# A change to a kernel

A Trainium2 kernel in raw Bass. Each change is traced through the code before it is run; then its result is given, and at the end why.

## The inputs

From the reference program:

~~~python
kernel_name = 'mk_adj_ffn_d1_adj_r2_8a59fe'
~~~

The reference program's inputs, by name, type and shape:

~~~text
x: float32 [8, 2048, 128]
adj: float32 [2048, 2048]
L0_gnn_W: float32 [128, 128]
L0_ffn_router_w: float32 [8, 128]
L0_ffn_w1: float32 [8, 128, 128]
L0_ffn_b1: float32 [8, 128]
L0_ffn_w2: float32 [8, 128, 128]
L0_ffn_b2: float32 [8, 128]
~~~

## The kernel

This version passes the check below. Parts that the changes do not touch are left out, as marked.

~~~python
import concourse.bass as bass
from concourse import mybir
from contextlib import ExitStack
FP32 = mybir.dt.float32
FP32R = mybir.dt.float32r
ALU = mybir.AluOpType
ACT = mybir.ActivationFunctionType
AX = mybir.AxisListType
P = 128
class Plan:
    pass
def wait(eng, semaphore, n):
    if not isinstance(n, int) or n > 0:
        eng.wait_ge(semaphore, n)
def block(m, k):
    return 16 * k + m if k < 8 else 16 * m + k - 120
def gnn_moe_kernel(nc, x, adj, gnn_w, router_w, w1, b1, w2, b2, out):
    B, N, D = x.shape
    E = router_w.shape[0]
    MB = N // P
    CW = 512
    Q = CW // P
    U = 2 * MB
    v = Plan()
    v.x, v.adj, v.gnn_w, v.router_w, v.w1, v.b1, v.w2, v.b2, v.out = x, adj, gnn_w, router_w, w1, b1, w2, b2, out
    v.B, v.N, v.D, v.E, v.MB, v.CW, v.Q, v.U = B, N, D, E, MB, CW, Q, U
    v.EPS = 1e-5
    assert D == P and MB == 16 and B == 2 * Q and E == 8
    v.s_dram = nc.dram_tensor("s_scratch", (MB, P, 2, MB, P), FP32, kind="Internal").ap()
    v.z_dram = nc.dram_tensor("z_scratch", (U, P, 2, CW), FP32, kind="Internal").ap()
    v.c_dram = nc.dram_tensor("c_scratch", (U, 3 * E, CW), FP32, kind="Internal").ap()
    v.res_dram = nc.dram_tensor("res_scratch", (U, P, CW), FP32, kind="Internal").ap()
# ... lines 33 to 37 left out
    with ctx:
        limit = nc.sbuf_usable_end
        cursor = [nc.sbuf_base]
        def sb(name, shape, dt, at=None):
            c = cursor if at is None else at
            size = 4
            for n in shape[1:]:
                size *= n
            c[0] = (c[0] + 63) // 64 * 64
            t = nc.alloc_sbuf_tensor_at(name, shape, dt, offset=c[0])
            c[0] += size
            return t
        def sem(name):
            return ctx.enter_context(nc.semaphore(name))
        v.banks = [ctx.enter_context(nc.psum_tensor(f"bank{i}", [P, 512], FP32)) for i in range(8)]
# ... lines 53 to 81 left out
        for i, start in enumerate((y0_at, misc, stage_at[1])):
# ... lines 83 to 85 left out
            ends[i] = at[0]
        assert ends[0] <= y0_at + (MB // 2) * CW * 4 and ends[2] <= stage_at[1] + 2 * N * 4
        setup_at = [ends[1]]
        v.col_sum = sb("col_sum", [P, MB, P], FP32, setup_at)
        v.deg_low = sb("deg_low", [P, MB, Q], FP32, setup_at)
        v.deg_row = sb("deg_row", [P, MB], FP32, setup_at)
        v.deg_raw = sb("deg_raw", [P, MB], FP32, setup_at)
        v.deg_none = sb("deg_none", [P, MB], FP32, setup_at)
        v.deg_safe = sb("deg_safe", [P, MB], FP32, setup_at)
        at = [setup_at[0]]
        v.x_raw = [sb(f"x_raw{i}", [P, Q, P], FP32, at) for i in range(2)]
        early = [stage_at[0]]
        v.x_raw += [sb(f"x_raw{i}", [P, Q, P], FP32, early) for i in (2, 3)]
        v.x_t = [sb(f"x_t{i}", [P, CW], FP32, at) for i in range(2)]
        v.x_stats = sb("x_stats", [P, Q, 6], FP32, at)
        v.x_mv = sb("x_mv", [P, Q, 3], FP32, at)
        v.x_var = sb("x_var", [P, U, Q], FP32, at)
        v.x_rstd = sb("x_rstd", [P, U, Q], FP32, at)
        v.y_scale = sb("y_scale", [P, MB, Q], FP32, at)
        assert at[0] <= limit, at
        late = at[0]
        at = [misc]
        v.x_res = sb("x_res", [P, Q, P], FP32, at)
        v.x1 = sb("x1", [P, Q, P], FP32, at)
        v.z = sb("z", [P, Q, P], FP32, at)
        v.res = sb("res", [P, Q, P], FP32, at)
        v.z_t = sb("z_t", [P, CW], FP32, at)
        v.z_hl = sb("z_hl", [P, 2, CW], FP32R, at)
        v.stats = sb("stats", [P, Q, 6], FP32, at)
        v.mv = sb("mv", [P, Q, 2], FP32, at)
        v.var_eps = sb("var_eps", [P, Q], FP32, at)
        v.rstd = sb("rstd", [P, Q], FP32, at)
        T = v.T = 4 * Q
        v.logits = sb("logits", [P, T, E], FP32, at)
        assert at[0] <= setup_at[0], at
        at = [at[0]]
        v.same = sb("same", [P, T, E], FP32, at)
        v.key = sb("key", [P, T, E], FP32, at)
        v.is_1st = sb("is_1st", [P, T, E], FP32, at)
        v.others = sb("others", [P, T, E], FP32, at)
        v.is_2nd = sb("is_2nd", [P, T, E], FP32, at)
        v.shifted = sb("shifted", [P, T, E], FP32, at)
        v.expo = sb("expo", [P, T, E], FP32, at)
        v.picked = sb("picked", [P, T, E], FP32, at)
        v.top = sb("top", [P, T], FP32, at)
        v.top_key = sb("top_key", [P, T], FP32, at)
        v.sum_all = sb("sum_all", [P, T], FP32, at)
        v.sum_top = sb("sum_top", [P, T], FP32, at)
        v.guarded = sb("guarded", [P, T], FP32, at)
        v.inv_top = sb("inv_top", [P, T], FP32, at)
        v.gate_parts = sb("gate_parts", [P, T, 32], FP32, at)
        assert at[0] <= setup_at[0], (at, setup_at)
        at = [late]
        v.gate_x = sb("gate_x", [P, T, 32], FP32, at)
        assert at[0] <= limit, (at, limit)
        at = [y0_at]
        v.w1_hi = sb("w1_hi", [P, E, P], FP32R, at)
        v.w1_lo = sb("w1_lo", [P, E, P], FP32R, at)
        v.w2_hi = sb("w2_hi", [P, E, P], FP32R, at)
# ... lines 145 to 156 left out
        R = v.R = 4
        at = [tri_at]
# ... lines 159 to 166 left out
            def _(sp):
                setup.sync(sp)
                graph.sync(sp)
                experts.sync(sp)
            @block_.gpsimd
            def _(pool):
                setup.gpsimd(pool)
                graph.gpsimd(pool)
                experts.gpsimd(pool)
            @block_.tensor
            def _(pe):
                setup.tensor(pe)
                graph.tensor(pe)
                experts.tensor(pe)
            @block_.scalar
            def _(act):
                setup.scalar(act)
                graph.scalar(act)
                experts.scalar(act)
            @block_.vector
            def _(dve):
                setup.vector(dve)
                graph.vector(dve)
                experts.vector(dve)
def project_program(nc, sem, v):
    Q, CW, MB = v.Q, v.CW, v.MB
# ... lines 193 to 206 left out
    KEPT_RAW = pr.KEPT_RAW = 4
# ... lines 208 to 210 left out
    def place(k):
        return (0, MB - 1 - k) if k < MB else (1, k - MB)
    def slot(k):
        return k % 4 if k < MB else k % 2
    def loads_until(k):
        return 16 * (k // 4 + 1) if k < MB else 16 * (MB // 4 + (k - MB) // 2 + 1)
    def load(sp, k):
        h, m = place(k)
        free = k - 3 if k < MB else k - 1
        wait(sp, xt_turned, free)
        wait(sp, x_mv_done, free)
        sp.dma_start(v.x_raw[slot(k)][:, :, :], v.x_units[h, m]).then_inc(x_in[slot(k)], 16)
    def average_w(pe):
        pe.matmul(ps_p[1][:, 0:P], v.mean_of[:, :], v.gnn_w_sb[:, :], start=True, stop=True).then_inc(w_mean_done, 1)
    def centre_w(dve):
        dve.wait_ge(w_mean_done, 1)
        dve.tensor_tensor(out=v.gnn_w_sb[:, :], in0=v.gnn_w_sb[:, :], in1=ps_p[1][:, 0:P],
                          op=ALU.subtract).then_inc(w_centred, 1)
    def statistics(dve, k):
        raw = v.x_raw[slot(k)]
        dve.wait_ge(x_in[slot(k)], loads_until(k))
        for q in range(Q):
            dve.bn_stats(out=v.x_stats[:, q, :], in_=raw[:, q, :])
        dve.drain()
        for q in range(Q):
            last = dve.bn_aggr(out=v.x_mv[:, q, 0:2], in_=v.x_stats[:, q, :])
        last.then_inc(x_mv_done, 1)
        dve.wait_ge(x_mv_done, k + 1)
        dve.tensor_reduce(out=v.x_var[:, k, :], in_=v.x_mv[:, :, 1:3], axis=AX.X, op=ALU.add).then_inc(x_var_done, 1)
    def invert(pool, ks):
        a, b = ks[0], ks[-1] + 1
        pool.wait_ge(x_var_done, b)
        pool.tensor_tensor(out=v.x_rstd[:, a:b, :].rearrange("p k q -> p (k q)"),
                           in0=v.x_var[:, a:b, :].rearrange("p k q -> p (k q)"), in1=v.neg_half[:, 0:Q * (b - a)],
                           op=ALU.pow).then_inc(x_rstd_done, b - a)
    def scale_kept(pool, k):
        _, m = place(k)
        pool.wait_ge(x_rstd_done, k + 1)
        pool.wait_ge(hw_kept, k + 1)
        hw = v.hw0[:, m, :].rearrange("p (q f) -> p q f", f=P)
        pool.tensor_tensor(out=hw, in0=hw, in1=v.x_rstd[:, k, :, None].to_broadcast([P, Q, P]),
                           op=ALU.mult).then_inc(hw_scaled, 1)
    def wait_scaled(eng, k):
        eng.wait_ge(hw_scaled, min(k + 1, KEPT_RAW))
        if k >= KEPT_RAW:
            eng.wait_ge(hw_kept, k + 1)
    def scale_by_d(pool, k):
        _, m = place(k)
        pool.wait_ge(x_rstd_done, k + 1)
        pool.tensor_scalar(v.y_scale[:, m, :], v.x_rstd[:, k, :], v.d_inv[:, m:m + 1], None,
                           ALU.mult).then_inc(y_scale_done, 1)
    def turn_x(pe, k):
        pe.wait_ge(x_in[slot(k)], loads_until(k))
        wait(pe, xt_copied, k)
        for q in range(Q):
            last = pe.transpose(ps_x[:, q * P:(q + 1) * P], v.x_raw[slot(k)][:, q, :], v.ident[:, :])
        last.then_inc(xt_turned, 1)
    def copy_x(act, k):
        act.wait_ge(xt_turned, k + 1)
        wait(act, hw_done, k - 1)
        act.activation(v.x_t[k % 2][:, :], ps_x[:, :], ACT.Copy).then_inc(xt_copied, 1)
# ... lines 272 to 285 left out
    def keep(act, k):
        _, m = place(k)
        act.wait_ge(hw_done, k + 1)
        if k < KEPT_RAW:
            act.activation(v.hw0[:, m, :], ps_p[k][:, :], ACT.Copy).then_inc(hw_kept, 1)
        else:
            act.wait_ge(x_rstd_done, k + 1)
            for q in range(Q):
                last = act.activation(v.hw0[:, m, q * P:(q + 1) * P], ps_p[k][:, q * P:(q + 1) * P], ACT.Identity,
                                      scale=v.x_rstd[:, k, q:q + 1])
            last.then_inc(hw_kept, 1)
    def scale(dve, k):
        _, m = place(k)
        staged = MB - 1 - (128 - 8 * m) // 17
        dve.wait_ge(v.st.hi_made, v.st.ops_before[staged + 1])
        dve.wait_ge(v.st.s_turned, v.st.groups_before[staged + 1])
        dve.wait_ge(v.st.lo_made, v.st.ops_before[staged + 1])
        dve.wait_ge(hw_done, k + 1)
        dve.wait_ge(y_scale_done, m + 1)
        dve.tensor_tensor(out=v.y1_whole[m][:, :].rearrange("p (q f) -> p q f", f=P),
                          in0=ps_p[k][:, :].rearrange("p (q f) -> p q f", f=P),
                          in1=v.y_scale[:, m, :, None].to_broadcast([P, Q, P]), op=ALU.mult).then_inc(y1_made, 1)
    def high(act, k):
        _, m = place(k)
        act.wait_ge(y1_made, m + 1)
        act.activation(v.y1[m][:, 0, :], v.y1_whole[m][:, :], ACT.Copy).then_inc(y1_hi_done, 1)
    def low(dve, k):
        _, m = place(k)
        dve.wait_ge(y1_hi_done, m + 1)
        dve.tensor_tensor(out=v.y1[m][:, 1, :], in0=v.y1_whole[m][:, :],
                          in1=v.y1[m][:, 0, :].bitcast(FP32), op=ALU.subtract).then_inc(y1_lo_done, 1)
    pr.load, pr.average_w, pr.centre_w, pr.statistics, pr.invert = load, average_w, centre_w, statistics, invert
    pr.scale_kept, pr.scale_by_d, pr.turn_x, pr.copy_x, pr.project = scale_kept, scale_by_d, turn_x, copy_x, project
    pr.keep, pr.scale, pr.high, pr.low, pr.wait_scaled = keep, scale, high, low, wait_scaled
    return pr
def stage_program(nc, sem, v):
    MB, Q = v.MB, v.Q
# ... lines 323 to 330 left out
    def column(u):
        return MB - 1 - u
    def n_groups(u):
        return (column(u) + Q - 1) // Q
# ... lines 335 to 337 left out
    def direct(u):
        n = column(u)
        if n < 8:
            return v.s_tri[:, 17 * n:16 * n + 16, :]
        return v.s_tri[:, 17 * n - 120:16 * 15 + n - 120 + 1:16, :]
    def diagonal(dve, u):
        n = column(u)
        dve.wait_ge(v.deg_step, v.deg_steps_until(n))
        b = block(n, n)
        dve.scalar_tensor_tensor(out=v.s_tri[:, b, :], in0=v.ident[:, :], scalar=v.deg_neg[:, n:n + 1],
                                 in1=v.s_tri[:, b, :], op0=ALU.mult, op1=ALU.add).then_inc(diag_done, 1)
    def high_direct(act, u):
        n = column(u)
        act.wait_ge(diag_done, u + 1)
        if u == 1:
            act.wait_ge(v.summed, v.all_groups)
        wait(act, st.acc_done, u - 1)
        wait(act, st.stage_out[u % 2], 16 * (u // 2))
        act.activation(v.stage[u % 2][:, 0, n:MB, :], direct(u), ACT.Copy).then_inc(hi_made, 1)
    def low_direct(dve, u):
        n = column(u)
        dve.wait_ge(hi_made, st.ops_before[u] + 1)
        dve.tensor_tensor(out=v.stage[u % 2][:, 1, n:MB, :], in0=direct(u),
                          in1=v.stage[u % 2][:, 0, n:MB, :].bitcast(FP32), op=ALU.subtract).then_inc(lo_made, 1)
    def turn_group(pe, u, g):
        n, G = column(u), st.groups_before[u] + g
        if G >= 2:
            pe.wait_ge(lo_made, ops_with[G - 2])
        for m in range(Q * g, min(Q * g + Q, n)):
            i = m - Q * g
            last = pe.transpose(ps_t[G % 2][:, i * P:(i + 1) * P], v.s_tri[:, block(n, m), :], v.ident[:, :])
        last.then_inc(s_turned, 1)
    def high_group(act, u, g):
        n, G = column(u), st.groups_before[u] + g
        a, b = Q * g, min(Q * g + Q, n)
        act.wait_ge(s_turned, G + 1)
        act.activation(v.stage[u % 2][:, 0, a:b, :].rearrange("p m f -> p (m f)"), ps_t[G % 2][:, 0:(b - a) * P],
                       ACT.Copy).then_inc(hi_made, 1)
    def low_group(dve, u, g):
        n, G = column(u), st.groups_before[u] + g
        a, b = Q * g, min(Q * g + Q, n)
        dve.wait_ge(hi_made, ops_with[G])
        dve.tensor_tensor(out=v.stage[u % 2][:, 1, a:b, :].rearrange("p m f -> p (m f)"),
                          in0=ps_t[G % 2][:, 0:(b - a) * P],
                          in1=v.stage[u % 2][:, 0, a:b, :].rearrange("p m f -> p (m f)").bitcast(FP32),
                          op=ALU.subtract).then_inc(lo_made, 1)
    st.n_groups, st.diagonal, st.high_direct, st.low_direct = n_groups, diagonal, high_direct, low_direct
    st.turn_group, st.high_group, st.low_group = turn_group, high_group, low_group
    return st
def setup_stage(nc, sem, v):
    E, MB, CW, Q, N = v.E, v.MB, v.CW, v.Q, v.N
# ... lines 389 to 405 left out
    ROWS = list(range(MB - 1, -1, -1))
    SET = [r % 3 if r < 8 else 3 + (r - 8) % 6 for r in range(MB)]
    HALVES = [(2, 0), (2, 1), (0, 0), (0, 1), (1, 0), (1, 1)]
    FREED_BY = [None, None, None, 0, 1, 2, 3, 4, 5, 5, 6, 6, 7, 7, 8, 9]
    low = low + [v.low[i][:, h * N // 2:(h + 1) * N // 2] for i, h in HALVES]
    up = up + [v.up[i][:, h * MB // 2:h * MB // 2 + MB // 2 - 1, :] for i, h in HALVES]
    PARTS = [(8, 16), (3, 8), (0, 3)]
    STEPS = 5
    LAST = 5
    EARLY_AT = ((15, 14), (13, 12))
    EARLY = 4
    SECOND_AT = (7, 5, 3, 0)
    JOBS = [2, 2, 2, 2, 1, 1, 1, 1, 1, 1, 1, 1, 0, 0, 0, 0]
# ... lines 419 to 421 left out
    def n_groups(j):
        return j // Q + 1
    first_group = [sum(n_groups(j) for j in ROWS[:r]) for r in range(MB + 1)]
    v.all_groups = first_group[MB]
    def until_row(j):
        return first_group[MB - j]
    def part_of(n):
        return [a <= n < b for a, b in PARTS].index(True)
# ... lines 430 to 433 left out
    def jobs(r):
        return range(job_first[r], job_first[r + 1]) if 0 <= r < MB else range(0)
    def row_part(j, a, b):
        if a < 8:
            return s_tri[:, 16 * a + j:16 * (b - 1) + j + 1:16, :]
        return s_tri[:, 16 * j + a - 120:16 * j + b - 120, :]
    def sync(sp):
        for r, j in enumerate(ROWS):
            s = SET[r]
            for k in jobs(r):
                pr.load(sp, k)
            if r >= 3:
                sp.wait_ge(summed, first_group[FREED_BY[r] + 1])
            sp.dma_start(low[s][:, 0:(j + 1) * P], v.adj[j * P:(j + 1) * P, 0:(j + 1) * P]).then_inc(low_in[s], 16)
            if j:
                sp.dma_start(up[s][:, 0:j, :],
                             v.adj[0:j * P, j * P:(j + 1) * P].rearrange("(i p) n -> p i n", p=P)).then_inc(up_in[s], 16)
    def gpsimd(pool):
        pool.memset(ident[:, :], 0.0).then_inc(consts_made, 1)
        pool.memset(v.one_col[:, :], 1.0).then_inc(consts_made, 1)
        pool.memset(v.mean_of[:, :], 1.0 / P).then_inc(consts_made, 1)
        pool.memset(v.neg_half[:, :], -0.5).then_inc(consts_made, 1)
        pool.memset(v.col_sum[:, MB - 1, :], 0.0).then_inc(consts_made, 1)
        for e in range(E):
            pool.memset(v.rev_iota[:, :, e:e + 1], float(E - e)).then_inc(consts_made, 1)
        pool.wait_ge(consts_made, 5 + E)
        pool.affine_select(out=ident[:, :], in_=ident[:, :], compare_op=ALU.not_equal, fill=1.0,
                           base=0, pattern=[[-1, P]], channel_multiplier=1).then_inc(consts_made, 1)
        def add_columns(j):
            pool.wait_ge(relued, until_row(j))
            wait(pool, col_added, 14 - j)
            for a, b in ((0, min(j, 8)), (8, j)):
                if b > a:
                    into, row = v.col_sum[:, a:b, :], row_part(j, a, b)
                    if j == MB - 2:
                        last = pool.tensor_copy(into, row)
                    else:
                        last = pool.tensor_tensor(out=into, in0=into, in1=row, op=ALU.add)
            last.then_inc(col_added, 1)
        def root(p):
            a, b = PARTS[p]
            pool.wait_ge(deg_step, STEPS * p + 4)
            pool.tensor_tensor(out=v.d_inv[:, a:b], in0=v.deg_safe[:, a:b], in1=v.neg_half[:, a:b],
                               op=ALU.pow).then_inc(d_ready, 1)
        for r, j in enumerate(ROWS):
            if r < 4:
                pr.invert(pool, jobs(r))
            for k in jobs(r - 1):
                if k < pr.KEPT_RAW:
                    pr.scale_kept(pool, k)
            if 4 <= r < 12:
                pr.invert(pool, jobs(r))
            if LAST <= j <= MB - 2:
                add_columns(j)
            if r == 10:
                root(0)
            if r == 14:
                root(1)
        root(2)
    def scalar(act):
# ... lines 494 to 497 left out
        def relu(r, j, g):
            n = first_group[r] + g
            act.wait_ge(summed, n + 1)
            row = row_part(j, Q * g, min(Q * g + Q, j + 1))
            act.activation(row, row, ACT.Relu, accum_out=v.deg_low[:, j, g:g + 1]).then_inc(relued, 1)
        def y_high(m):
            act.wait_ge(d_ready, part_of(m) + 1)
            pr.wait_scaled(act, MB - 1 - m)
            if m < 8:
                act.wait_ge(summed, first_group[12])
            act.activation(v.y0_hi[:, m, :], v.hw0[:, m, :], ACT.Identity,
                           scale=v.d_inv[:, m:m + 1]).then_inc(y_hi_done, 1)
        act.wait_ge(zeroed, 1)
        for r, j in enumerate(ROWS):
# ... lines 512 to 592 left out
    def vector(dve):
# ... lines 594 to 596 left out
        def add(r, j, g):
            n = first_group[r] + g
            s = SET[r]
            dve.wait_ge(turned, n + 1)
            a, b = Q * g, min(Q * g + Q, j + 1)
            dve.tensor_tensor(out=row_part(j, a, b),
                              in0=ps_a[n % 3][:, 0:(b - a) * P].rearrange("p (a f) -> p a f", f=P),
                              in1=low[s][:, a * P:b * P].rearrange("p (a f) -> p a f", f=P),
                              op=ALU.add).then_inc(summed, 1)
        def degrees(p):
# ... lines 607 to 616 left out
            dve.scalar_tensor_tensor(out=v.deg_safe[:, a:b], in0=v.deg_raw[:, a:b], scalar=0.5, in1=v.deg_none[:, a:b],
                                     op0=ALU.mult, op1=ALU.add).then_inc(deg_step, 1)
            dve.wait_ge(deg_step, first + 4)
            dve.tensor_scalar(v.deg_neg[:, a:b], v.deg_safe[:, a:b], -2.0, None, ALU.mult).then_inc(deg_step, 1)
        def outward():
            dve.wait_ge(d_ready, len(PARTS))
            dve.tensor_scalar(v.d_out[:, :], v.d_inv[:, :], -0.5, None, ALU.mult).then_inc(d_out_made, 1)
        def y_low(m):
            dve.wait_ge(y_hi_done, MB - m)
            dve.scalar_tensor_tensor(out=v.y0_lo[:, m, :], in0=v.hw0[:, m, :], scalar=v.d_inv[:, m:m + 1],
                                     in1=v.y0_hi[:, m, :].bitcast(FP32), op0=ALU.mult,
                                     op1=ALU.subtract).then_inc(y_lo_done, 1)
        pr.centre_w(dve)
        for r, j in enumerate(ROWS):
# ... lines 631 to 649 left out
        degrees(2)
        for m in range(MB - 1 - EARLY, -1, -1):
            y_low(m)
            if m == 10:
                st.diagonal(dve, 1)
                st.low_direct(dve, 1)
            if m in SECOND_AT:
                st.low_group(dve, 1, SECOND_AT.index(m))
            if m == 3:
                outward()
    stage = Plan()
    stage.sync, stage.gpsimd, stage.tensor, stage.scalar, stage.vector = sync, gpsimd, tensor, scalar, vector
    return stage
def graph_stage(nc, sem, v):
    B, E, MB, CW, Q, U, T = v.B, v.E, v.MB, v.CW, v.Q, v.U, v.T
    ident, pr, st = v.ident, v.pr, v.st
    acc = [v.banks[0], v.banks[1]]
    ps_z, ps_r = v.banks[6], v.banks[7]
    acc_done = st.acc_done
    stage_in = [sem(f"stage_in{i}") for i in range(2)]
    evicted = sem("evicted")
    x_res_in = sem("x_res_in")
    x1_done = sem("x1_done")
    mv_done = sem("mv_done")
    var_done = sem("var_done")
    rstd_done = sem("rstd_done")
    z_done = sem("z_done")
    res_done = sem("res_done")
    zt_done = sem("zt_done")
    z_t_done = sem("z_t_done")
    z_hi_done = sem("z_hi_done")
    z_lo_done = sem("z_lo_done")
    logits_done = sem("logits_done")
    logits_copied = sem("logits_copied")
    route_step = sem("route_step")
    shift_done = sem("shift_done")
    exp_done = sem("exp_done")
    gate_done = sem("gate_done")
    gate_turned = sem("gate_turned")
    pad_made = sem("pad_made")
    res_out = [sem(f"res_out{h}") for h in range(2)]
    z_out = [sem(f"z_out{h}") for h in range(2)]
    gate_out = [sem(f"gate_out{h}") for h in range(2)]
    gate_last = sem("gate_last")
    v.acc_done = acc_done
    v.half_stores = [[(res_out[h], 16 * MB), (z_out[h], 16 * MB), (gate_out[h], 16 * MB - 64 * h)]
                     for h in range(2)]
    v.half_stores[1].append((gate_last, 64))
    STEPS_A, STEPS_B = 11, 6
    STEPS = STEPS_A + STEPS_B
    def half(u):
        return u // MB
    def node_block(u):
        return MB - 1 - u if u < MB else u - MB
    def unit(u):
        return MB * half(u) + node_block(u)
    def jobs(u):
        return [MB + 2 * (u - 8), MB + 2 * (u - 8) + 1] if 8 <= u < MB else []
    def slot(u):
        return 3 - u % 4 if u < MB else u % 4
    def store_gates(eng, batch):
        eng.wait_ge(gate_turned, batch + 1)
        w = min(unit(4 * batch), unit(4 * batch + 3))
        rows = v.c_dram[w:w + 4].rearrange("w e (g c) -> g e w c", g=4)
        for g in range(4):
            eng.dma_start(rows[g], v.gate_x[32 * g:32 * g + 3 * E, :, :].rearrange(
                "e (w q) t -> e w (q t)", q=Q)).then_inc(gate_last if batch == U // 4 - 1 else gate_out[half(4 * batch)], 16)
    def landed(eng, sems, u):
        if u > MB:
            eng.wait_ge(sems[1], 16 * (u - MB))
        elif u > 0:
            eng.wait_ge(sems[0], 16 * u)
    def sync(sp):
        def store_stage(u):
            sp.wait_ge(st.lo_made, st.ops_before[u + 1])
            sp.dma_start(v.s_dram[node_block(u)], v.stage[u % 2][:, :, :, :].bitcast(FP32)).then_inc(st.stage_out[u % 2], 16)
        def load_stage(n):
            s = (n + 1) % 2
            sp.wait_ge(acc_done, MB + n - 1)
            if n == 2:
                for i in range(2):
                    sp.wait_ge(st.stage_out[i], 16 * 7)
            sp.dma_start(v.stage[s][:, :, :, :].bitcast(FP32), v.s_dram[n]).then_inc(stage_in[s], 16)
        def load_x(u):
            wait(sp, x1_done, u)
            sp.dma_start(v.x_res[:, :, :], v.x_units[half(u), node_block(u)]).then_inc(x_res_in, 16)
        def store_unit(u):
            sp.wait_ge(res_done, u + 1)
            sp.dma_start(v.res_dram[unit(u)], v.res[:, :, :].rearrange("p q f -> p (q f)")).then_inc(res_out[half(u)], 16)
            sp.wait_ge(z_hi_done, u + 1)
            sp.wait_ge(z_lo_done, u + 1)
            sp.dma_start(v.z_dram[unit(u)], v.z_hl[:, :, :].bitcast(FP32)).then_inc(z_out[half(u)], 16)
        v.store_unit, v.store_gates = store_unit, store_gates
        sp.wait_ge(v.summed, v.all_groups)
        for u in range(U):
            if MB < u + 1 < U and node_block(u + 1) >= 2:
                load_stage(node_block(u + 1))
            if u < MB - 2:
# ... lines 748 to 754 left out
            if u == MB + 7:
                v.place_b2_low(sp)
            if u >= 7 and u % 4 == 3:
                store_gates(sp, (u - 7) // 4)
            if u == U - 2:
# ... lines 760 to 762 left out
    def tensor(pe):
        def turn_z(u):
            pe.wait_ge(z_done, u + 1)
            wait(pe, z_t_done, u)
            for q in range(Q):
                last = pe.transpose(ps_z[:, q * P:(q + 1) * P], v.z[:, q, :], ident[:, :])
            last.then_inc(zt_done, 1)
        def route(u):
            pe.wait_ge(z_t_done, u + 1)
            wait(pe, logits_copied, u)
            for q in range(Q):
                last = pe.matmul(ps_r[:, q * E:(q + 1) * E], v.z_t[:, q * P:(q + 1) * P], v.rwt_sb[:, :],
                                 start=True, stop=True)
            last.then_inc(logits_done, 1)
        def between(u, i):
            ks = jobs(u)
            groups = range(st.n_groups(u + 1)) if u + 1 < MB else range(0)
            if i == 2:
                if ks:
                    pr.turn_x(pe, ks[0])
                for g in groups[0:2] if u else ():
                    st.turn_group(pe, u + 1, g)
            if u == 0 and i in (4, 7, 11, 14):
                st.turn_group(pe, 1, (4, 7, 11, 14).index(i))
            if ks and i == 6:
                pr.project(pe, ks[0])
                pr.turn_x(pe, ks[1])
            if ks and i == 9:
                pr.project(pe, ks[1])
            if i == 12:
                if u:
                    turn_z(u - 1)
                for g in groups[2:4] if u else ():
                    st.turn_group(pe, u + 1, g)
            if u and i == 15:
                route(u - 1)
        pe.wait_ge(v.relued, v.all_groups)
# ... lines 800 to 807 left out
                if node_block(u) >= 2:
                    pe.wait_ge(stage_in[s], 16 * (node_block(u) // 2))
                order = range(MB)
            wait(pe, evicted, u - 1)
            out = acc[u % 2]
            for i, m in enumerate(order):
                if u == 0:
                    pe.wait_ge(v.y_lo_done, MB - m)
                if u == MB:
                    pe.wait_ge(pr.y1_lo_done, m + 1)
                y_hi, y_lo = (v.y0_hi[:, m, :], v.y0_lo[:, m, :]) if h == 0 else (v.y1[m][:, 0, :], v.y1[m][:, 1, :])
                s_hi, s_lo = v.stage[s][:, 0, m, :], v.stage[s][:, 1, m, :]
                pe.matmul(out[:, :], s_hi, y_hi, start=(i == 0), stop=False)
                pe.matmul(out[:, :], s_hi, y_lo, start=False, stop=False)
                last = pe.matmul(out[:, :], s_lo, y_hi, start=False, stop=(i == MB - 1))
                if i == MB - 1:
                    last.then_inc(acc_done, 1)
                between(u, i + 1)
        v.tail_tensor = {7: [(turn_z, U - 1)], 10: [(route, U - 1)]}
    def scalar(act):
        def evict(u):
            act.wait_ge(acc_done, u + 1)
            wait(act, res_done, u)
            n = node_block(u)
            act.activation(v.x1[:, :, :].rearrange("p q f -> p (q f)"), acc[u % 2][:, :], ACT.Relu,
                           scale=v.d_out[:, n:n + 1]).then_inc(evicted, 1)
        def copy_z(u):
            act.wait_ge(zt_done, u + 1)
            wait(act, logits_done, u)
            wait(act, z_lo_done, u)
            act.activation(v.z_t[:, :], ps_z[:, :], ACT.Copy).then_inc(z_t_done, 1)
            landed(act, z_out, u)
            act.wait_ge(z_t_done, u + 1)
            act.activation(v.by_group(v.z_hl[:, 0, :]), v.by_tile(v.z_t[:, :]), ACT.Copy).then_inc(z_hi_done, 1)
        def exps(batch):
            act.wait_ge(shift_done, batch + 1)
            act.activation(v.expo[:, :, :], v.shifted[:, :, :], ACT.Exp).then_inc(exp_done, 1)
        def store_last(u):
            act.wait_ge(res_done, u + 1)
            act.dma_start(v.res_dram[unit(u)], v.res[:, :, :].rearrange("p q f -> p (q f)")).then_inc(res_out[1], 16)
            act.wait_ge(z_hi_done, u + 1)
            act.wait_ge(z_lo_done, u + 1)
            act.dma_start(v.z_dram[unit(u)], v.z_hl[:, :, :].bitcast(FP32)).then_inc(z_out[1], 16)
        act.wait_ge(v.d_out_made, 1)
        for u in range(U):
            ahead = u + 1 < MB
            ks = jobs(u)
            if u:
                evict(u - 1)
            if ahead and u:
                st.high_direct(act, u + 1)
            for g in range(4):
                if ks and g < 2:
                    pr.copy_x(act, ks[g])
                if ks and g >= 2:
                    pr.high(act, ks[g - 2])
                if u and ahead and g < st.n_groups(u + 1):
                    st.high_group(act, u + 1, g)
            if u:
                copy_z(u - 1)
            if u >= 5 and u % 4 == 1:
                exps((u - 5) // 4)
            if u == MB + 5:
                v.weights_high(act)
        evict(U - 1)
        v.tail_scalar = {8: [(copy_z, U - 1)], 12: [(store_last, U - 1)], 17: [(exps, 7)]}
    def gpsimd(pool):
        def finish_unit(u):
            pool.wait_ge(var_done, u + 1)
            pool.tensor_tensor(out=v.rstd[:, :], in0=v.var_eps[:, :], in1=v.neg_half[:, 0:Q],
                               op=ALU.pow).then_inc(rstd_done, 1)
            pool.wait_ge(rstd_done, u + 1)
            wait(pool, zt_done, u)
            for q in range(Q):
                last = pool.tensor_scalar(v.z[:, q, :], v.x1[:, q, :], v.mv[:, q, 0:1], v.rstd[:, q:q + 1],
                                          ALU.subtract, ALU.mult)
            last.then_inc(z_done, 1)
            pool.wait_ge(z_done, u + 1)
            landed(pool, res_out, u)
            pool.tensor_tensor(out=v.res[:, :, :], in0=v.x1[:, :, :], in1=v.z[:, :, :], op=ALU.add).then_inc(res_done, 1)
        pool.wait_ge(v.summed, v.all_groups)
        pool.memset(v.gate_parts[:, :, 3 * E:], 0.0).then_inc(pad_made, 1)
        for u in range(U):
            if u:
                finish_unit(u - 1)
            if jobs(u + 1):
                pr.invert(pool, jobs(u + 1))
                for k in jobs(u + 1):
                    pr.scale_by_d(pool, k)
            if u == MB + 4:
                pool.wait_ge(acc_done, MB)
                v.zero_rows(pool)
            if u == MB + 5:
                v.weights_low(pool)
        finish_unit(U - 1)
    def vector(dve):
        def mid(u):
            dve.wait_ge(evicted, u + 1)
            dve.wait_ge(x_res_in, 16 * (u + 1))
            dve.tensor_tensor(out=v.x1[:, :, :], in0=v.x1[:, :, :], in1=v.x_res[:, :, :], op=ALU.add).then_inc(x1_done, 1)
            dve.wait_ge(x1_done, u + 1)
            for q in range(Q):
                dve.bn_stats(out=v.stats[:, q, :], in_=v.x1[:, q, :])
            dve.drain()
            wait(dve, z_done, u)
            for q in range(Q):
                last = dve.bn_aggr(out=v.mv[:, q, :], in_=v.stats[:, q, :])
            last.then_inc(mv_done, 1)
            dve.wait_ge(mv_done, u + 1)
            dve.tensor_scalar(v.var_eps[:, :], v.mv[:, :, 1], v.EPS, None, ALU.add).then_inc(var_done, 1)
        def z_low(u):
            dve.wait_ge(z_hi_done, u + 1)
            dve.tensor_tensor(out=v.by_group(v.z_hl[:, 1, :]), in0=v.by_tile(v.z_t[:, :]),
                              in1=v.by_group(v.z_hl[:, 0, :].bitcast(FP32)), op=ALU.subtract).then_inc(z_lo_done, 1)
        def copy_logits(u):
            dve.wait_ge(logits_done, u + 1)
            dve.tensor_copy(v.logits[:, Q * slot(u):Q * slot(u) + Q, :].rearrange("p q e -> p (q e)"),
                            ps_r[:, 0:Q * E]).then_inc(logits_copied, 1)
        def spread(t):
            return t[:, :, None].to_broadcast([P, T, E])
        choices = ((v.logits, v.is_1st), (v.others, v.is_2nd))
        def largest(batch, n):
            values, k = choices[n][0], STEPS * batch + 6 * n
            if n == 0:
                dve.wait_ge(logits_copied, 4 * batch + 4)
            dve.tensor_reduce(out=v.top[:, :], in_=values[:, :, :], axis=AX.X, op=ALU.max).then_inc(route_step, 1)
            dve.wait_ge(route_step, k + 1)
            if n == 0:
                wait(dve, exp_done, batch)
                dve.tensor_tensor(out=v.shifted[:, :, :], in0=values[:, :, :], in1=spread(v.top),
                                  op=ALU.subtract).then_inc(shift_done, 1)
            dve.tensor_tensor(out=v.same[:, :, :], in0=values[:, :, :], in1=spread(v.top),
                              op=ALU.is_equal).then_inc(route_step, 1)
        def first_of(batch, n):
            (values, chosen), k = choices[n], STEPS * batch + 6 * n
            dve.wait_ge(route_step, k + 2)
            dve.tensor_tensor(out=v.key[:, :, :], in0=v.same[:, :, :], in1=v.rev_iota[:, :, :],
                              op=ALU.mult).then_inc(route_step, 1)
            dve.wait_ge(route_step, k + 3)
            dve.tensor_reduce(out=v.top_key[:, :], in_=v.key[:, :, :], axis=AX.X, op=ALU.max).then_inc(route_step, 1)
# ... lines 948 to 951 left out
            if n == 0:
                dve.scalar_tensor_tensor(out=v.others[:, :, :], in0=chosen[:, :, :], scalar=-3.0e38, in1=values[:, :, :],
                                         op0=ALU.mult, op1=ALU.add).then_inc(route_step, 1)
                dve.wait_ge(route_step, k + 6)
        def add_picked(batch):
            first = STEPS * batch + STEPS_A
            dve.tensor_tensor(out=v.same[:, :, :], in0=v.is_1st[:, :, :], in1=v.is_2nd[:, :, :],
                              op=ALU.add).then_inc(route_step, 1)
            dve.wait_ge(exp_done, batch + 1)
            dve.tensor_reduce(out=v.sum_all[:, :], in_=v.expo[:, :, :], axis=AX.X, op=ALU.add)
            dve.wait_ge(route_step, first + 1)
            dve.tensor_tensor(out=v.picked[:, :, :], in0=v.expo[:, :, :], in1=v.same[:, :, :],
                              op=ALU.mult).then_inc(route_step, 1)
            dve.wait_ge(route_step, first + 2)
            dve.tensor_reduce(out=v.sum_top[:, :], in_=v.picked[:, :, :], axis=AX.X, op=ALU.add).then_inc(route_step, 1)
        def weigh(batch):
            first = STEPS * batch + STEPS_A
            dve.wait_ge(route_step, first + 3)
            dve.scalar_tensor_tensor(out=v.guarded[:, :], in0=v.sum_all[:, :], scalar=1e-12, in1=v.sum_top[:, :],
                                     op0=ALU.mult, op1=ALU.max).then_inc(route_step, 1)
            dve.wait_ge(route_step, first + 4)
            dve.reciprocal(v.inv_top[:, :], v.guarded[:, :]).then_inc(route_step, 1)
            dve.wait_ge(route_step, first + 5)
            wait(dve, gate_turned, batch)
            dve.tensor_tensor(out=v.gate_parts[:, :, 0:E], in0=v.picked[:, :, :], in1=spread(v.inv_top),
                              op=ALU.mult).then_inc(route_step, 1)
        def split_gate(batch):
            gate, high, low = (v.gate_parts[:, :, i * E:(i + 1) * E] for i in range(3))
            dve.wait_ge(route_step, STEPS * batch + STEPS)
            dve.tensor_copy(high.bitcast(FP32R), gate)
            dve.drain()
            dve.tensor_tensor(out=low.bitcast(FP32R), in0=gate, in1=high, op=ALU.subtract).then_inc(gate_done, 1)
        def turn_gates(batch):
            dve.wait_ge(gate_done, batch + 1)
            dve.wait_ge(pad_made, 1)
            if batch > 4:
                dve.wait_ge(gate_out[1], 64 * (batch - 4))
            else:
                wait(dve, gate_out[0], 64 * batch)
            dve.transpose(v.gate_x[:, :, :].rearrange("p t c -> p (t c)"),
                          v.gate_parts[:, :, :].rearrange("p t c -> p (t c)")).then_inc(gate_turned, 1)
        def pick(batch):
            for n in range(2):
                largest(batch, n)
                first_of(batch, n)
        def share(batch):
            add_picked(batch)
            weigh(batch)
            split_gate(batch)
            turn_gates(batch)
        for u in range(U):
            ahead = u + 1 < MB
            ks = jobs(u)
            if u:
                mid(u - 1)
            if ahead and u:
                st.low_direct(dve, u + 1)
            for g in range(4):
                if u and ahead and g < st.n_groups(u + 1):
                    st.low_group(dve, u + 1, g)
                if ks and g < 2:
                    pr.scale(dve, ks[g])
                if ks and g >= 2:
                    pr.low(dve, ks[g - 2])
                if g == 1 and u >= 5 and u % 4 == 1:
                    pick((u - 5) // 4)
                if g == 1 and u >= 6 and u % 4 == 2:
                    share((u - 6) // 4)
            for k in jobs(u + 1):
                pr.statistics(dve, k)
            if u + 2 < MB:
                st.diagonal(dve, u + 2)
            if u:
                z_low(u - 1)
                copy_logits(u - 1)
        mid(U - 1)
        v.tail_vector = {9: [(z_low, U - 1)], 11: [(copy_logits, U - 1)], 15: [(largest, 7, 0)], 19: [(first_of, 7, 0)],
                         23: [(largest, 7, 1)], 27: [(first_of, 7, 1)], 31: [(add_picked, 7)], 35: [(weigh, 7)],
                         39: [(split_gate, 7)], 43: [(turn_gates, 7)]}
    stage = Plan()
    stage.sync, stage.gpsimd, stage.tensor, stage.scalar, stage.vector = sync, gpsimd, tensor, scalar, vector
    return stage
def graph_tail(parts, t):
    for part, *of in parts.get(t, []):
        part(*of)
def expert_stage(nc, sem, v):
    E, MB, CW, Q, U, R = v.E, v.MB, v.CW, v.Q, v.U, v.R
    ps_h = [v.banks[2], v.banks[3]]
    ps_o = [v.banks[0], v.banks[1]]
    ps_t = v.banks[5]
    LAG = 3
    KNOWN = 6
    weights_in = [sem(f"weights_in{i}") for i in range(2)]
    b2_in = sem("b2_in")
    b2_placed = sem("b2_placed")
    zero_made = sem("zero_made")
    w_hi_made = sem("w_hi_made")
    w_lo_made = sem("w_lo_made")
    z_in = [sem(f"z_in{i}") for i in range(2)]
    c_in = [sem(f"c_in{i}") for i in range(2)]
    c_all_in = [sem(f"c_all_in{i}") for i in range(4)]
    r_in = [sem(f"r_in{i}") for i in range(2)]
    h_done = sem("h_done")
# ... lines 1055 to 1063 left out
    def load_weights(sp):
        sp.dma_start(v.w_raw[:, 0, :, :], v.w1.rearrange("e d h -> d e h")).then_inc(weights_in[0], 16)
        sp.dma_start(v.w_raw[:, 1, :, :], v.w2.rearrange("e h d -> h e d")).then_inc(weights_in[1], 16)
        for i in range(2):
            sp.dma_start(v.b2_raw[i * E:(i + 1) * E, :], v.b2).then_inc(b2_in, 16)
    def weights_high(act):
        for i, high in enumerate((v.w1_hi, v.w2_hi)):
            act.wait_ge(weights_in[i], 16)
            act.activation(high[:, :, :], v.w_raw[:, i, :, :], ACT.Copy).then_inc(w_hi_made, 1)
        act.wait_ge(b2_in, 32)
        act.wait_ge(zero_made, 3)
        act.activation(v.b2_parts[0:2 * E, :], v.b2_raw[:, :], ACT.Copy).then_inc(w_hi_made, 1)
    def zero_rows(pool):
        for rows in (v.b2_parts, v.c_parts[0], v.c_parts[1]):
            pool.memset(rows[:, :].bitcast(FP32), 0.0).then_inc(zero_made, 1)
    def weights_low(pool):
        for i, (high, low) in enumerate(((v.w1_hi, v.w1_lo), (v.w2_hi, v.w2_lo))):
            pool.wait_ge(w_hi_made, i + 1)
            pool.tensor_tensor(out=low[:, :, :], in0=v.w_raw[:, i, :, :], in1=high[:, :, :].bitcast(FP32),
                               op=ALU.subtract).then_inc(w_lo_made, 1)
        pool.wait_ge(w_hi_made, 3)
        pool.tensor_tensor(out=v.b2_lo[:, :], in0=v.b2_raw[0:E, :], in1=v.b2_parts[0:E, :].bitcast(FP32),
                           op=ALU.subtract).then_inc(w_lo_made, 1)
    def place_b2_low(sp):
        sp.wait_ge(w_lo_made, 3)
        sp.dma_start(v.b2_parts[2 * E:3 * E, :].bitcast(FP32), v.b2_lo[:, :].bitcast(FP32)).then_inc(b2_placed, 16)
    v.load_weights, v.weights_high, v.weights_low, v.place_b2_low = load_weights, weights_high, weights_low, place_b2_low
    v.zero_rows = zero_rows
    def over_units(eng, body):
        for u in range(KNOWN):
            body(u // 2, u % 2, u)
        with eng.Fori(KNOWN // 2, U // 2) as h:
            for s in range(2):
                body(h, s, 2 * h + s)
    def load_unit(sp, h, s, u):
        known = isinstance(u, int)
        if not known:
            u = sp.snap(u)
        if known and u == 1:
            sp.wait_ge(v.acc_done, U - 1)
        unit_gates = v.c_dram[bass.ds(u, 1)]
# ... lines 1105 to 1121 left out
    def load_first(sp):
        for stored, count in v.half_stores[0]:
            sp.wait_ge(stored, count)
        sp.wait_ge(zero_made, 3)
        load_unit(sp, 0, 0, 0)
    v.load_first = load_first
    def sync(sp):
        load_unit(sp, 0, 1, 1)
        with sp.Fori(1, MB // 2) as h:
            for s in range(2):
                load_unit(sp, h, s, 2 * h + s)
        for stored, count in v.half_stores[1]:
            sp.wait_ge(stored, count)
        with sp.Fori(MB // 2, MB) as h:
            for s in range(2):
                load_unit(sp, h, s, 2 * h + s)
    def gpsimd(pool):
        def store(h, s, u):
            pool.wait_ge(fin_done, u + 1)
            half, n = (0, u) if isinstance(u, int) else (u // MB, u & (MB - 1))
            rows = v.out_units[bass.ds(half, 1), bass.ds(n, 1)]
            pool.dma_start(rows.rearrange("a c p q f -> p (a c q) f"),
                           v.fin[s][:, :].rearrange("p (q f) -> p q f", f=P)).then_inc(stored[s], 16)
            if isinstance(u, int) and u == KNOWN - 1:
                v.store_gates(pool, U // 4 - 1)
        over_units(pool, store)
        for s in range(2):
            pool.wait_ge(stored[s], 16 * (U // 2))
    def tensor(pe):
        def up_product(s, u, e):
            t = E * u + e
            k = e % 2
            if e == 0:
                pe.wait_ge(z_in[s], 8 * u + (16 - 8 * s))
            wait(pe, gelu_done, t - 1)
            pe.matmul(ps_h[k][:, :], v.w1_hi[:, e, :], v.z_e[s][:, 0, :], start=True, stop=False)
            pe.matmul(ps_h[k][:, :], v.w1_hi[:, e, :], v.z_e[s][:, 1, :], start=False, stop=False)
            pe.matmul(ps_h[k][:, :], v.w1_lo[:, e, :], v.z_e[s][:, 0, :], start=False, stop=True).then_inc(h_done, 1)
        def down_product(s, u, e):
            t = E * u + e
            if e == 0:
                wait(pe, ot_copied, u - 1)
                pe.wait_ge(c_in[s], 16 * u + (32 - 16 * s))
                pe.matmul(ps_o[s][:, :], v.b2_parts[:, :], v.c_parts[s][:, :], start=True, stop=False)
            pe.wait_ge(hi_done, t + 1)
            hi, lo = v.g_hi[e % R], v.g_lo[e % R]
            pe.matmul(ps_o[s][:, :], v.w2_lo[:, e, :], hi[:, :], start=False, stop=False)
            pe.matmul(ps_o[s][:, :], v.w2_hi[:, e, :], hi[:, :], start=False, stop=False)
            pe.wait_ge(lo_done, t + 1)
            pe.matmul(ps_o[s][:, :], v.w2_hi[:, e, :], lo[:, :], start=False, stop=(e == E - 1)).then_inc(o_done, 1)
        def turn_out(u):
            pe.wait_ge(ot_copied, u + 1)
            wait(pe, fin_done, u)
            for q in range(Q):
                last = pe.transpose(ps_t[:, q * P:(q + 1) * P], v.o_t[:, q * P:(q + 1) * P], v.ident[:, :])
            last.then_inc(o_turned, 1)
# ... lines 1178 to 1180 left out
        def body(h, s, u):
            known = isinstance(u, int)
            for e in range(E):
                up_product(s, u, e)
                if e >= LAG:
                    down_product(s, u, e - LAG)
                elif not (known and u == 0):
                    down_product(1 - s, u - 1, E + e - LAG)
                if e == 4 and not (known and u == 0):
                    turn_out(u - 1)
                if known:
                    graph_tail(v.tail_tensor, E * u + e)
# ... lines 1193 to 1196 left out
    def scalar(act):
        def gelu(u, e):
            t = E * u + e
            act.wait_ge(h_done, t + 1)
            wait(act, gated_done, t - R + 1)
            act.activation(v.act_h[e % R][:, :], ps_h[e % 2][:, :], ACT.Gelu,
                           bias=v.b1_sb[:, e:e + 1]).then_inc(gelu_done, 1)
        def high(u, e):
            t = E * u + e
            act.wait_ge(gated_done, t + 1)
            wait(act, o_done, t - R + 1)
            act.activation(v.g_hi[e % R][:, :], v.gated[e % R][:, :], ACT.Copy).then_inc(hi_done, 1)
        def copy_out(u, s):
            act.wait_ge(o_done, E * u + E)
            wait(act, o_turned, u)
            act.activation(v.by_tile(v.o_t[:, :]), v.by_group(ps_o[s][:, :]), ACT.Copy).then_inc(ot_copied, 1)
        def body(h, s, u):
            known = isinstance(u, int)
            for e in range(E):
                gelu(u, e)
                if e >= 1:
                    high(u, e - 1)
                elif not (known and u == 0):
                    high(u - 1, E - 1)
                if e == 3 and not (known and u == 0):
                    copy_out(u - 1, 1 - s)
                if known:
                    graph_tail(v.tail_scalar, E * u + e)
# ... lines 1225 to 1227 left out
    def vector(dve):
        def scale(u, s, e):
            t = E * u + e
            if e % (E // 2) == 0:
                dve.wait_ge(c_all_in[2 * s + e // (E // 2)], 8 * u + (16 - 8 * s))
            dve.wait_ge(gelu_done, t + 1)
            wait(dve, hi_done, t - R + 1)
            dve.tensor_tensor(out=v.gated[e % R][:, :], in0=v.c_all[s][:, e, :], in1=v.act_h[e % R][:, :],
                              op=ALU.mult).then_inc(gated_done, 1)
        def low(u, e):
            dve.wait_ge(hi_done, E * u + e + 1)
            dve.tensor_tensor(out=v.g_lo[e % R][:, :], in0=v.gated[e % R][:, :],
                              in1=v.g_hi[e % R][:, :].bitcast(FP32), op=ALU.subtract).then_inc(lo_done, 1)
        def finish(u, s):
            dve.wait_ge(o_turned, u + 1)
            dve.wait_ge(r_in[s], 8 * u + (16 - 8 * s))
            wait(dve, stored[s], 8 * u - 8 * s)
            dve.tensor_tensor(out=v.fin[s][:, :], in0=ps_t[:, :], in1=v.r_e[s][:, :], op=ALU.add).then_inc(fin_done, 1)
        def body(h, s, u):
            known = isinstance(u, int)
            for e in range(E):
                scale(u, s, e)
                if e >= 1:
                    low(u, e - 1)
                elif not (known and u == 0):
                    low(u - 1, E - 1)
                if e == 6 and not (known and u == 0):
                    finish(u - 1, 1 - s)
                if known:
                    graph_tail(v.tail_vector, E * u + e)
# ... lines 1258 to 1263 left out
_INS = ["x", "adj", "L0_gnn_W", "L0_ffn_router_w", "L0_ffn_w1", "L0_ffn_b1", "L0_ffn_w2", "L0_ffn_b2"]
def kernel(**inputs):
# ... lines 1266 to 1270 left out
    for name in _INS:
        a = np.ascontiguousarray(inputs[name])
        arrays[f"in_{name}"] = a
        args.append(nc.dram_tensor(f"in_{name}", a.shape, mybir.dt.from_np(a.dtype), kind="ExternalInput").ap())
    args.append(nc.dram_tensor("out", inputs["x"].shape, FP32, kind="ExternalOutput").ap())
# ... lines 1276 to 1279 left out
~~~

## The check

Each version is built for the chip and then run in the instruction-level simulator with its race detector on. The run must end, and the outputs must be finite and agree with the reference within bounds. A version can fail by a data race, a semaphore race, a deadlock, NaN or inf, wrong values, a read of memory that it has not written, or a refusal by the build. The simulator fills memory that was never written with NaN and refuses most reads of bytes that still belong to an earlier tile.

## Change 1, to the kernel above

~~~diff
--- before.py
+++ after.py
@@ -115,6 +115,7 @@
         v.mv = sb("mv", [P, Q, 2], FP32, at)
         v.var_eps = sb("var_eps", [P, Q], FP32, at)
         v.rstd = sb("rstd", [P, Q], FP32, at)
+        v.shift = sb("shift", [P, Q], FP32, at)
         T = v.T = 4 * Q
         v.logits = sb("logits", [P, T, E], FP32, at)
         assert at[0] <= setup_at[0], at
@@ -673,6 +674,7 @@
     mv_done = sem("mv_done")
     var_done = sem("var_done")
     rstd_done = sem("rstd_done")
+    z_shift_done = sem("z_shift_done")
     z_done = sem("z_done")
     res_done = sem("res_done")
     zt_done = sem("zt_done")
@@ -831,6 +833,14 @@
             n = node_block(u)
             act.activation(v.x1[:, :, :].rearrange("p q f -> p (q f)"), acc[u % 2][:, :], ACT.Relu,
                            scale=v.d_out[:, n:n + 1]).then_inc(evicted, 1)
+        def normalize(u):
+            act.wait_ge(z_shift_done, u + 1)
+            wait(act, zt_done, u)
+            wait(act, res_done, u)
+            for q in range(Q):
+                last = act.activation(v.z[:, q, :], v.x1[:, q, :], ACT.Identity, bias=v.shift[:, q:q + 1],
+                                      scale=v.rstd[:, q:q + 1])
+            last.then_inc(z_done, 1)
         def copy_z(u):
             act.wait_ge(zt_done, u + 1)
             wait(act, logits_done, u)
@@ -857,6 +867,8 @@
             if ahead and u:
                 st.high_direct(act, u + 1)
             for g in range(4):
+                if u and g == 2:
+                    normalize(u - 1)
                 if ks and g < 2:
                     pr.copy_x(act, ks[g])
                 if ks and g >= 2:
@@ -870,18 +882,13 @@
             if u == MB + 5:
                 v.weights_high(act)
         evict(U - 1)
+        normalize(U - 1)
         v.tail_scalar = {8: [(copy_z, U - 1)], 12: [(store_last, U - 1)], 17: [(exps, 7)]}
     def gpsimd(pool):
         def finish_unit(u):
             pool.wait_ge(var_done, u + 1)
             pool.tensor_tensor(out=v.rstd[:, :], in0=v.var_eps[:, :], in1=v.neg_half[:, 0:Q],
                                op=ALU.pow).then_inc(rstd_done, 1)
-            pool.wait_ge(rstd_done, u + 1)
-            wait(pool, zt_done, u)
-            for q in range(Q):
-                last = pool.tensor_scalar(v.z[:, q, :], v.x1[:, q, :], v.mv[:, q, 0:1], v.rstd[:, q:q + 1],
-                                          ALU.subtract, ALU.mult)
-            last.then_inc(z_done, 1)
             pool.wait_ge(z_done, u + 1)
             landed(pool, res_out, u)
             pool.tensor_tensor(out=v.res[:, :, :], in0=v.x1[:, :, :], in1=v.z[:, :, :], op=ALU.add).then_inc(res_done, 1)
@@ -915,6 +922,10 @@
             last.then_inc(mv_done, 1)
             dve.wait_ge(mv_done, u + 1)
             dve.tensor_scalar(v.var_eps[:, :], v.mv[:, :, 1], v.EPS, None, ALU.add).then_inc(var_done, 1)
+        def shift_z(u):
+            dve.wait_ge(rstd_done, u + 1)
+            dve.scalar_tensor_tensor(out=v.shift[:, :], in0=v.mv[:, :, 0], scalar=-1.0, in1=v.rstd[:, :],
+                                     op0=ALU.mult, op1=ALU.mult).then_inc(z_shift_done, 1)
         def z_low(u):
             dve.wait_ge(z_hi_done, u + 1)
             dve.tensor_tensor(out=v.by_group(v.z_hl[:, 1, :]), in0=v.by_tile(v.z_t[:, :]),
@@ -1007,6 +1018,8 @@
             if ahead and u:
                 st.low_direct(dve, u + 1)
             for g in range(4):
+                if u and g == 1:
+                    shift_z(u - 1)
                 if u and ahead and g < st.n_groups(u + 1):
                     st.low_group(dve, u + 1, g)
                 if ks and g < 2:
@@ -1025,6 +1038,7 @@
                 z_low(u - 1)
                 copy_logits(u - 1)
         mid(U - 1)
+        shift_z(U - 1)
         v.tail_vector = {9: [(z_low, U - 1)], 11: [(copy_logits, U - 1)], 15: [(largest, 7, 0)], 19: [(first_of, 7, 0)],
                          23: [(largest, 7, 1)], 27: [(first_of, 7, 1)], 31: [(add_picked, 7)], 35: [(weigh, 7)],
                          39: [(split_gate, 7)], 43: [(turn_gates, 7)]}
~~~

### Trace

1. The hunks in order.
 - SBUF: `v.shift` [P, 4] FP32 is added after `v.rstd` in the `misc` run, which moves `logits` through `gate_parts`.
 - Semaphore `z_shift_done` is added.
 - ScalarE gains `normalize(u)`. It waits z_shift_done, zt_done and res_done, reads x1, shift and rstd, writes z, and increments z_done.
 - The call sits at g == 2 in ScalarE's loop, before copy_x/high/high_group.
 - `normalize(U - 1)` follows `evict(U - 1)`. GpSimd loses its waits on rstd_done and zt_done, the four tensor_scalars and their z_done increment.
 - VectorE gains `shift_z(u)`, writing -mean*rstd.
 - It is called at g == 1, and once after `mid(U - 1)`.

2. Space. From misc: x_res, x1, z and res take 8192 bytes, z_t 2048, z_hl 4096, giving 14336. Stats takes 96, padded to 128; mv, var_eps and rstd take 64 each, so shift starts at 14656 and logits at 14720. Eight [P,16,8] tiles after logits run from 15232 to 19328, six small ones to 19712, gate_parts to 21760. The bound `setup_at[0]` is a list cursor, already advanced by col_sum (8192), deg_low (256) and four 64-byte tiles: 8704 past ends[1]. The allocation of ends[1] is left out. One low row [P,N] and 15 up blocks, as `HALVES` implies, would be 15872, making the bound about 24576. Growth is only 64 bytes, with some 2.8 KB spare on that reading.

3. Does the move put bytes over something live? Shift lies in the span used by setup staging. VectorE first writes it in `shift_z(0)`, after its `add` calls, each waiting `turned`, and after `mid(0)`. That mid needs ScalarE's evict of an accumulator that PE began only after `pe.wait_ge(v.relued, v.all_groups)`. Staging is dead by then. The gate_parts pad still falls in the col_sum span, and its memset follows `root(2)`, which waits deg_step 14. With `STEPS = 5`, that is the last part's safe degree, computed after the column sums; the column_sum body itself is left out. The shift of 64 bytes keeps it in columns 7 to 11, as before.

4. Operand legality. `activation(... Identity, bias=[P,1], scale=[P,1])` uses SBUF FP32 operands. The Trainium skill (ScalarE: Activation LUTs) gives func(scale*in + bias) with both as per-partition pointers. The result is x1*rstd - mean*rstd, algebraically (x1-mean)*rstd. `scalar_tensor_tensor` reads mv[:, :, 0], a stride-2 [P,4], times -1.0 times rstd [P,4]; shapes match and all start at partition 0. Rounding differs near 1e-7, far too small to matter except at a near-exact routing tie.

5. Are inputs ready, u = 0? VectorE mid(0): x1_done 1, mv_done 1, var_done 1. GpSimd writes rstd, rstd_done 1. VectorE `dve.wait_ge(rstd_done, u + 1)`, writes shift, z_shift_done 1. ScalarE waits z_shift_done 1, so x1, rstd and shift all precede it through that chain. The same values plus 16 or 31 hold for u = 16 and u = 31.

6. Are overwrites safe?
 - z: could unit u's write hit a live reader? The readers of unit u-1 are PE's transposes and GpSimd's res add. `wait(act, zt_done, u)` and `wait(act, res_done, u)` cover both.
 - rstd: GpSimd's next pow follows its own `pool.wait_ge(z_done, u + 1)` of the previous unit, and that z_done follows both normalize and shift_z.
 - shift: shift_z(u) follows rstd_done u+1, which is behind z_done u.
 - mv and var_eps: mid(u) has `wait(dve, z_done, u)` before bn_aggr, after shift_z(u-1) and the pow.
 - x1: evict(u) waits res_done u, which follows z_done u.

7. The removed `wait_ge(rstd_done)` on GpSimd guarded a read that left with it. The res add still waits z_done u+1, which carries x1_done transitively. z_done has one incrementing engine, once per unit; the increment is on the fourth activation. The skill calls ScalarE's queue strict FIFO, and the four are independent writes of one pipelined stream, the same form as `keep`. z_shift_done likewise has one source and one waiter. No count can be met by another increment.

8. Can the new loop ScalarE → VectorE → GpSimd → ScalarE lock? Take u = 8, jobs 16 and 17. ScalarE before normalize(7): evict(7), high_direct(9), copy_x(16), high_group(9,0), copy_x(17), high_group(9,1). These need PE's turn_x and turn_group at i = 2 and turn_x(17) at i = 6. PE's first z_done need is turn_z(7) at i = 12, later. turn_group(9,0) and (9,1) wait for lo_made of groups G-2, from unit 8, finished in VectorE's previous trip. VectorE before shift_z(7): mid(7), low_direct(9), low_group(9,0), scale(16). They need ScalarE's high_direct and high_group at g = 0, project(16) at i = 6, and y_scale_done 1 from GpSimd's trip 7. For m = 0, staged = 15 - 7 = 8, staged in trip 7. Inner waits of project are left out, but scale(16) precedes shift_z, so the bank freed by it does not depend on the new code.

9. Does shift_z or the new res_done wait introduce an earlier demand? evict(7) already requires res_done 7, the value normalize(7) asks for. GpSimd's path to rstd(7) is then inverts and scale_by_d for jobs(8), fed by statistics in VectorE's trip 7. Closed.

10. Other groups: turn_group(u+1,2) at i = 12 comes after turn_z(u-1), and ScalarE reaches high_group(.,2) after normalize. turn_group(.,3) needs low_group(.,1), after shift_z in VectorE's g = 1, and shift_z needs nothing from PE's i = 12. At u = 1, groups of unit 2 follow the same order. At u = 15 and u ≥ 16 there are no groups; normalize waits only on VectorE.

11. Weights, trips 20 and 21: zero_rows follows finish_unit(19), needing normalize(19) in ScalarE's trip 20, before weights_high in trip 21. weights_low follows finish_unit(20), needing normalize(20), placed before weights_high. No cycle.

12. End, u = 31: evict(31) needs res_done 31; mid(31), GpSimd's pow, shift_z(31), normalize(31), z_done 32. zt_done 31 comes from turn_z(30) in PE's unit 31. PE's turn_z(31) in the tail then passes, ahead of copy_z(31). The res store of unit 30 needs z_low(30), issued in VectorE's trip 31, so `landed` completes.

13. The riskiest new access is ScalarE overwriting z while GpSimd or PE still reads it. It is closed by the two waits in normalize; rstd reuse is closed by GpSimd's retained z_done wait. No fault stands, so the forecast is a pass.

Verdict before the run: it passes the check (chance of passing: 95 in 100).

### Result

The version passed the check. It also gave the right result on a Trainium2 chip.

## Why change 1 passed

A near version deadlocked:

~~~text
DeadlockException: Deadlock detected!
simulate(): machine quiescent with 51 timeline(s) still parked — deadlock:
  core 0 I-1863: parked on SemWait { wait: SyncWait { sync_type: semaphore, id: 165, ant_name: Some("z_done"), wait_mode: sem_ge_imm, wait_value: Some(1), wait_reg: None }, receive_overhead_ns: 29 }
  core 0 I-1882: parked on DeviceAcq
~~~

From that version to this one:

~~~diff
--- before.py
+++ after.py
@@ -868,4 +868,6 @@
                 st.high_direct(act, u + 1)
             for g in range(4):
+                if u and g == 2:
+                    normalize(u - 1)
                 if ks and g < 2:
                     pr.copy_x(act, ks[g])
~~~

Change 1 takes the four `tensor_scalar` writes of `v.z`, and their `z_done` increment, away from GpSimd. By the printed code the only source of `z_done` is then `last.then_inc(z_done, 1)` in `normalize`. Every unit needs one such increment, because PE's `turn_z`, GpSimd's `finish_unit` and VectorE's `mid` all wait on it. The in-loop call `normalize(u - 1)` at `g == 2` supplies units 0 to 30, and `normalize(U - 1)` supplies unit 31.

The near version lacks just the two in-loop lines. Its message shows an instruction parked on `z_done` with wait value 1, so unit 0's increment never came. The message names no engine; GpSimd's `pool.wait_ge(z_done, u + 1)`, PE's `turn_z(0)` and VectorE's `wait(dve, z_done, u)` in `mid(1)` all ask for 1. By the code, ScalarE stops in trip 1 at `high_group` for unit 2, group 2, before it can reach `copy_z(0)` or the final call: that group's `s_turned` comes from a `turn_group` that PE issues at `i == 12` only after `turn_z(0)`.

The call's place also holds: it comes after `evict(u - 1)`, and before both `high_group` of group 2, which needs PE to be past `turn_z(u - 1)`, and `copy_z(u - 1)`. Its inputs follow `act.wait_ge(z_shift_done, u + 1)`. The waits on `zt_done` and `res_done` in `normalize` protect z's previous readers; removing them is not run. The deciding rule, that every wait needs a reachable increment, comes from the code and the message.

The trace in hindsight. Steps 5 to 8 decided it: the chain of semaphores per unit, z reuse, and no cycle at trip 8. Step 5 gives `z_shift_done` 1 before `normalize(0)`. Step 10 is false in "normalize waits only on VectorE": it also waits `zt_done` from PE and `res_done` from GpSimd. Step 12 is false in "The res store of unit 30 needs z_low(30)": that store waits `res_done` 31; the z store behind it waits `z_lo_done` 31. Neither error touches the outcome. Step 2's bound rested on the left-out allocation of `ends[1]`, and step 8 on the left-out body of `project`; the pass settles that this build fits and this order does not lock. The chip run, too, gave the right result.

To carry over. When the producing instruction and its increment move to another engine, check that the new producer is called once for every unit, before that engine's first wait that depends on it, and not only at the tail.
